# A change to a kernel

A Trainium2 kernel in raw Bass. Each change is traced through the code before it is run; then its result is given, and at the end why.

## The inputs

From the reference program:

~~~python
kernel_name = 'mk_rec_standalone_d1_rec_r8_b161b8'
~~~

The reference program's inputs, by name, type and shape:

~~~text
r_goby_idx: int32 [2048]
r_is_indel: int32 [2048]
r_matches_ref: int32 [2048]
r_from_seq: int32 [2048, 64]
r_to_seq: int32 [2048, 64]
r_count_fwd: int32 [2048]
r_count_rev: int32 [2048]
r_nwf_numbers: int32 [11, 2048, 32]
r_nwf_freqs: int32 [11, 2048, 32]
L0_rec_goby_emb: float32 [100, 4]
L0_rec_bool_emb: float32 [2, 2]
L0_rec_count_emb: float32 [12500, 5]
L0_rec_base_emb: float32 [85, 6]
L0_rec_seq_Wx: float32 [6, 256]
L0_rec_seq_Wh: float32 [64, 256]
L0_rec_seq_b: float32 [256]
L0_rec_nwf_num_emb: float32 [6, 1000, 4]
L0_rec_nwf_freq_emb: float32 [6, 1000, 4]
L0_rec_nwf_Wx: float32 [6, 8, 32]
L0_rec_nwf_Wh: float32 [6, 8, 32]
L0_rec_nwf_b: float32 [6, 32]
L0_rec_reduce_W: float32 [234, 64]
L0_rec_reduce_b: float32 [64]
~~~

## The kernel

This version passes the check below.

~~~python
from contextlib import ExitStack
import numpy as np
import concourse.bass as bass
from concourse import mybir
F32 = mybir.dt.float32
BF16 = mybir.dt.bfloat16
I32 = mybir.dt.int32
I16 = mybir.dt.int16
ALU = mybir.AluOpType
ACT = mybir.ActivationFunctionType
P = 128
B = 2048
SLOTS = B // P
LANES = P
SEQ_T, NWF_T = 64, 32
SEQ_H, SEQ_E, VOCAB = 64, 6, 85
NWF_H, NWF_E, NWF_ROWS = 8, 8, 1000
FEATURES = 11
COLS = FEATURES * LANES
SETS = [(0, 2), (2, 2), (4, 2), (6, 2), (8, 1), (9, 2)]
NSETS = len(SETS)
OUT = 64
CH = 512
CELLS = []
for _r in range(NWF_T + 1):
    for _p in range(2):
        if _r < NWF_T:
            CELLS += [("seq", 2 * _r + _p, 0), ("seq", 2 * _r + _p, 1)]
        if _r:
            CELLS.append(("nwf", _r - 1, _p))
NCELLS = len(CELLS)
NUMBER = {x: n for n, x in enumerate(CELLS)}
NWF_AT = [(0, 512), (1024, 192)]
SEGMENTS = [([(0, 0, 256), (1, 256, 256)], [(2, 0, 256), (3, 256, 256)]),
            ([(4, 0, 128), (5, 128, 64)], [(5, 0, 192)])]
GATES = [(2, ACT.Tanh), (0, ACT.Sigmoid), (1, ACT.Sigmoid), (3, ACT.Sigmoid)]
FORGET = 2
PAIRS = []
for _m, (_f, _n) in enumerate(SETS):
    if _n == 2:
        PAIRS += [[(_ty, _m, (0, 1)), (_ty, _m, (2, 3))] for _ty in range(2)]
    else:
        PAIRS.append([(_ty, _m, (0, 1, 2, 3)) for _ty in range(2)])
NPAIRS = len(PAIRS)
ALL_PAIRS = NPAIRS * NWF_T
SET_LAST = [max(j for j, pair in enumerate(PAIRS) if pair[0][1] == m) for m in range(NSETS)]
STORED = [[0, 1, 2, 3, 5, 4], [4, 0, 1, 2, 3, 5]]
def set_at(ty, m):
    return sum(SETS[k][1] for k in STORED[ty][:STORED[ty].index(m)])
def stored_pair(j):
    ty, m, quads = PAIRS[j][0]
    return (FEATURES * ty + set_at(ty, m)) // 2
PAIRS_AT = [[] for _ in CELLS]
SETS_AT = [[] for _ in CELLS]
for _r in range(NWF_T):
    _j = NPAIRS * _r
    _share = [3, 3, 3, 2] if _r == 0 else [2, 2, 2, 2, 2, 1]
    _first = NUMBER["seq", 2 * _r, 0]
    for _k, _n in enumerate(_share):
        PAIRS_AT[_first + _k] = list(range(_j, _j + _n))
        _j += _n
        SETS_AT[_first + _k + 1] += [(_r, m) for m in range(NSETS)
                                     if _j - _n <= NPAIRS * _r + SET_LAST[m] < _j]
AHEAD, X_RING = 2, 3
LOW_RING, HIGH_RING, HOT_RING, KEPT_RING = 3, 4, 2, 4
def later_seq(n):
    kind, step, k = CELLS[n]
    s = 2 * step + k + AHEAD
    return s if kind == "seq" and s < 2 * SEQ_T else None
LAST = NCELLS - 1
LAST_SEQ = NUMBER["seq", SEQ_T - 1, 1]
USES = [("sx", _s) for _s in range(AHEAD)]
for _n in range(NCELLS):
    USES += [("x", _r, _m) for _r, _m in SETS_AT[_n]]
    USES += [("gate", _n, 0), ("gate", _n, 1), ("gate", _n, 3)]
    if later_seq(_n) is not None:
        USES.append(("sx", later_seq(_n)))
    if _n == LAST_SEQ + 1:
        USES.append(("small",))
USE = {x: n for n, x in enumerate(USES)}
LOW_BASE, LOW_BITS = 128.0, 0x4300
HIGH_BASE, HIGH_BITS = 2.0, 0x4000
SMALL_DIMS = 19
REST = FEATURES * NWF_H + SMALL_DIMS
X_ROWS = 9 * SEQ_E
C_ID, C_RED, C_DIAG, C_LOW, C_HIGH, C_SEQ, C_XP, C_BP, C_ALL = 0, 128, 192, 256, 257, 258, 259, 262, 265
def at_least(eng, sem, value):
    if value > 0:
        eng.wait_ge(sem, value)
def build(nc, goby_idx, is_indel, matches_ref, from_seq, to_seq, count_fwd, count_rev, numbers, freqs,
          goby_emb, bool_emb, count_emb, base_emb, seq_Wx, seq_Wh, seq_b, num_emb, freq_emb,
          nwf_Wx, nwf_Wh, nwf_b, reduce_W, reduce_b, consts, out):
    ctx = ExitStack()
    with ctx:
        def sb(name, shape, dt, stack=ctx):
            return stack.enter_context(nc.sbuf_tensor(name, shape, dt))
        def sem(name):
            return ctx.enter_context(nc.semaphore(name))
        low_dram = nc.dram_tensor("low_digits", [NWF_T, 2 * FEATURES, 4, CH], BF16, kind="Internal").ap()
        high_dram = nc.dram_tensor("high_digits", [NWF_T, FEATURES, 4, 2, CH], BF16, kind="Internal").ap()
        tok_dram = nc.dram_tensor("seq_tokens", [SEQ_T, SLOTS // 2, 2, 2, LANES], BF16, kind="Internal").ap()
        h_dram = nc.dram_tensor("last_h", [SLOTS, NWF_H, COLS], F32, kind="Internal").ap()
        cst = sb("cst", [P, C_ALL], F32)
        seq_wh = sb("seq_wh", [P, 4, SEQ_H], F32)
        seq_wx = sb("seq_wx", [P, 4, SEQ_H], BF16)
        seq_out_w = sb("seq_out_w", [P, OUT], F32)
        nwf_w = sb("nwf_w", [P, 2, NSETS, 4, 64], F32)
        nwf_bias = sb("nwf_bias", [P, NSETS * 4, 8, 8], BF16)
        ones = sb("ones", [P, CH], BF16)
        tab = sb("tab", [P, 3, 2 * NSETS, 32], BF16)
        seq_tab = sb("seq_tab", [P, 64], BF16)
        rest_w = sb("rest_w", [REST, OUT], F32)
        small_rows = sb("small_rows", [P, SLOTS, 32], F32)
        few_idx = sb("few_idx", [P, 5, SLOTS], I32)
        nwf_rows = sb("nwf_rows", [P, NSETS * 4, 8], F32)
        bias_f = sb("bias_f", [P, NSETS * 32], F32)
        prep = ExitStack()
        nidx = FEATURES * SLOTS * NWF_T
        nwf_in = [sb(f"nwf_in{k}", [P, nidx], I32, prep) for k in range(2)]
        seq_in = [sb(f"seq_in{k}", [P, SLOTS * SEQ_T], I32, prep) for k in range(2)]
        near = sb("near", [P, nidx], I16, prep)
        wrap = sb("wrap", [P, nidx], I16, prep)
        dig = [sb(f"dig{k}", [P, nidx], BF16, prep) for k in range(2)]
        turned = [sb(f"turned{k}", [P, nidx], BF16, prep) for k in range(2)]
        ident_bf = sb("ident_bf", [P, P], BF16, prep)
        NT = 2 * NSETS + 1
        tab_f = sb("tab_f", [P, NT, 32], F32, prep)
        tab_r = sb("tab_r", [P, NT, 32], F32, prep)
        tab_p = sb("tab_p", [P, 3, NT, 32], BF16, prep)
        XB = 4 * SEQ_H + NSETS * 32
        xb_f = sb("xb_f", [P, XB], F32, prep)
        xb_r = sb("xb_r", [P, XB], F32, prep)
        xb_p = sb("xb_p", [P, 3, XB], BF16, prep)
        xb_s = sb("xb_s", [P, XB], F32, prep)
        xb_t = sb("xb_t", [P, XB], F32, prep)
        few_in = sb("few_in", [P, 5, SLOTS], I32, prep)
        few_f = sb("few_f", [P, 5, SLOTS], F32, prep)
        tp = [prep.enter_context(nc.psum_tensor(f"tp{n}", [P, 4, LANES], BF16)) for n in range(4)]
        s_cst = sem("s_cst")
        s_few = sem("s_few")
        s_in = [sem(f"s_in{k}") for k in range(4)]
        s_zero = sem("s_zero")
        s_weights = sem("s_weights")
        s_rows = sem("s_rows")
        s_tables = sem("s_tables")
        s_late = sem("s_late")
        s_gather = sem("s_gather")
        s_few_idx = sem("s_few_idx")
        s_small_set = sem("s_small_set")
        s_digits = sem("s_digits")
        s_turned = sem("s_turned")
        s_evicted = sem("s_evicted")
        s_stored = [sem(f"s_stored{k}") for k in range(2)]
        s_chain = sem("s_chain")
        PASSES = [(0, "seq"), (1, "seq"), (2, "low"), (2, "high"), (3, "low"), (3, "high")]
        GROUPS = [2] * 2 + [FEATURES] * 4
        STORES = [2] * 2 + [4, 8] * 2
        groups_before = [sum(GROUPS[:n]) for n in range(len(PASSES) + 1)]
        def stores_before(n):
            return sum(STORES[m] for m in range(n) if m % 2 == n % 2)
        def turned_at(n, grp):
            flat = turned[n % 2][:, :]
            if n < 2:
                return flat[:, grp * CH:(grp + 1) * CH].rearrange("p (q l) -> p q l", q=4)
            ty, m = PASSES[n][0] - 2, [m for m, (f, count) in enumerate(SETS) if f <= grp < f + count][0]
            at, count = set_at(ty, m) * CH, SETS[m][1]
            return flat[:, at:at + count * CH].rearrange("p (q i l) -> p q i l", q=4, i=count)[:, :, grp - SETS[m][0], :]
        def store_pass(sp, n):
            k, kind = PASSES[n]
            half = turned[n % 2]
            sp.wait_ge(s_evicted, groups_before[n + 1])
            if kind == "seq":
                for odd in range(2):
                    sp.dma_start(tok_dram[:, :, k, odd, :], half[64 * odd:64 * odd + 64, 0:8 * LANES]
                                 .rearrange("p (h l) -> p h l", h=8)).then_inc(s_stored[n % 2], 16)
            else:
                for r in range(4):
                    rows = half[32 * r:32 * r + 32, :]
                    if kind == "low":
                        sp.dma_start(low_dram[:, FEATURES * (k - 2):FEATURES * (k - 1), r, :],
                                     rows.rearrange("p (u c) -> p u c", c=CH)).then_inc(s_stored[n % 2], 16)
                        continue
                    whole, one, pairs = (0, 10, 0) if k == 2 else (1, 0, 6)
                    sp.dma_start(high_dram[:, pairs:pairs + 5, r, :, :].rearrange("t j u c -> t j (u c)"),
                                 rows[:, whole * CH:(whole + 10) * CH].rearrange("p (j c) -> p j c", j=5)
                                 ).then_inc(s_stored[n % 2], 16)
                    sp.dma_start(high_dram[:, 5, r, k - 2, :], rows[:, one * CH:(one + 1) * CH]
                                 ).then_inc(s_stored[n % 2], 16)
        weight_dmas, row_dmas, table_dmas, late_dmas = [], [], [], []
        for base in (0, 64):
            weight_dmas.append((seq_wh[base:base + 64, :, :].rearrange("p g u -> p (g u)"), seq_Wh))
            for n in range(9):
                weight_dmas.append((xb_f[base + SEQ_E * n:base + SEQ_E * (n + 1), 0:4 * SEQ_H], seq_Wx))
            weight_dmas.append((xb_f[base + X_ROWS:base + X_ROWS + 3, 0:4 * SEQ_H],
                                seq_b[None, :].to_broadcast([3, 4 * SEQ_H])))
            weight_dmas.append((xb_f[base:base + 3, 4 * SEQ_H:XB],
                                nwf_b.rearrange("m g -> (m g)")[None, :].to_broadcast([3, NSETS * 32])))
        for s in range(8):
            for base, w in ((0, nwf_Wh), (64, nwf_Wx)):
                row_dmas.append((nwf_rows[base + 8 * s:base + 8 * s + 8, :, :].rearrange(
                    "p (m g) u -> p m (g u)", m=NSETS), w.rearrange("m d c -> d m c")))
        for ty, src in enumerate((num_emb, freq_emb)):
            for m in range(NSETS):
                t = tab_f[:, 2 * m + ty, :].rearrange("p (a d) -> p a d", d=4)
                table_dmas.append((t[:, 0:7, :], src[m, 0:7 * P, :].rearrange("(a b) d -> b a d", b=P)))
                table_dmas.append((t[0:NWF_ROWS - 7 * P, 7, :], src[m, 7 * P:NWF_ROWS, :]))
        table_dmas.append((tab_f[0:VOCAB, 2 * NSETS, 0:SEQ_E], base_emb))
        for at, src in ((0, reduce_W[146:234, :]), (88, reduce_W[0:8, :]), (96, reduce_W[136:146, :]),
                        (106, reduce_b[None, :])):
            late_dmas.append((rest_w[at:at + src.shape[0], :], src))
        late_dmas.append((seq_out_w[:, :], reduce_W[8:136, :]))
        def gather_small(pool, places):
            for n, s in places:
                table = (goby_emb, bool_emb, bool_emb, count_emb, count_emb)[n]
                at, width = ((0, 4), (4, 2), (6, 2), (8, 5), (13, 5))[n]
                nc.gpsimd.indirect_dma_start(
                    out=small_rows[:, s, at:at + width], out_offset=None, in_=table,
                    in_offset=bass.IndirectOffsetOnAxis(ap=few_idx[:, n, s:s + 1], axis=0)).then_inc(s_gather, 16)
        SMALL = [(n, s) for n in range(5) for s in range(SLOTS)]
        EARLY = 36
        LATE = 4
        with nc.Block() as block:
            @block.sync
            def _(sp):
                for n, src in enumerate((goby_idx, is_indel, matches_ref, count_fwd, count_rev)):
                    sp.dma_start(few_in[:, n, :], src.rearrange("(b s) -> b s", s=SLOTS)).then_inc(s_few, 16)
                for k, src in enumerate((from_seq, to_seq)):
                    sp.dma_start(seq_in[k][:, :], src.rearrange("(b s) t -> b (s t)", s=SLOTS)).then_inc(s_in[k], 16)
                sp.dma_start(cst[:, :], consts).then_inc(s_cst, 16)
                for k, src in enumerate((numbers, freqs)):
                    sp.dma_start(nwf_in[k][:, :].rearrange("p (j c) -> p j c", j=FEATURES),
                                 src.rearrange("j (b s) t -> b j (s t)", s=SLOTS)).then_inc(s_in[2 + k], 16)
                for n in range(2):
                    store_pass(sp, n)
                sp.wait_ge(s_zero, 1)
                for dst, src in table_dmas:
                    sp.dma_start(dst, src).then_inc(s_tables, 16)
                for dst, src in weight_dmas:
                    sp.dma_start(dst, src).then_inc(s_weights, 16)
                store_pass(sp, 2)
                store_pass(sp, 3)
                for dst, src in row_dmas:
                    sp.dma_start(dst, src).then_inc(s_rows, 16)
                store_pass(sp, 4)
                store_pass(sp, 5)
                for n in range(2):
                    sp.wait_ge(s_stored[n], 16 * stores_before(len(PASSES) + n))
                sp.wait_ge(s_rows, 16 * len(row_dmas))
            @block.scalar
            def _(act):
                for n, (k, kind) in enumerate(PASSES):
                    if n >= 2:
                        act.wait_ge(s_stored[n % 2], 16 * stores_before(n))
                    for grp in range(GROUPS[n]):
                        at = groups_before[n] + grp
                        act.wait_ge(s_turned, at + 1)
                        nc.scalar.copy(turned_at(n, grp), tp[at % 4][:, :, :]).then_inc(s_evicted, 1)
            @block.gpsimd
            def _(pool):
                nc.gpsimd.memset(small_rows[:, :, :], 0.0).then_inc(s_small_set, 1)
                pool.wait_ge(s_small_set, 1)
                nc.gpsimd.memset(small_rows[:, :, 18:19], 1.0).then_inc(s_small_set, 1)
                nc.gpsimd.memset(ones[:, :], 1.0)
                pool.wait_ge(s_small_set, 2)
                pool.wait_ge(s_few_idx, 1)
                gather_small(pool, SMALL[:EARLY])
            @block.vector
            def _(dve):
                chain = [0]
                def link(ins):
                    chain[0] += 1
                    ins.then_inc(s_chain, 1)
                    dve.wait_ge(s_chain, chain[0])
                nc.vector.memset(tab_f[:, :, :], 0.0)
                nc.vector.memset(seq_tab[:, :], 0.0)
                nc.vector.memset(xb_f[:, :], 0.0).then_inc(s_zero, 1)
                def in_range(near, wrap, src, rows):
                    link(nc.vector.tensor_scalar(near, src, float(-rows), float(rows - 1), ALU.max, ALU.min))
                    link(nc.vector.tensor_scalar(wrap, near, 0.0, float(rows), ALU.is_lt, ALU.mult))
                    link(nc.vector.tensor_tensor(near, near, wrap, ALU.add))
                dve.wait_ge(s_few, 16 * 5)
                for n, rows in enumerate((100, 2, 2, 12500, 12500)):
                    in_range(few_f[:, n, :], few_idx[:, n, :], few_in[:, n, :], rows)
                nc.vector.tensor_copy(few_idx[:, :, :], few_f[:, :, :]).then_inc(s_few_idx, 1)
                dve.wait_ge(s_cst, 16)
                link(nc.vector.tensor_copy(ident_bf[:, :], cst[:, C_ID:C_ID + P]))
                for n, (k, kind) in enumerate(PASSES):
                    w = SLOTS * SEQ_T if k < 2 else nidx
                    if kind != "high":
                        dve.wait_ge(s_in[k], 16)
                        in_range(near[:, 0:w], wrap[:, 0:w], seq_in[k][:, :] if k < 2 else nwf_in[k - 2][:, :],
                                 VOCAB if k < 2 else NWF_ROWS)
                    if n >= 2:
                        dve.wait_ge(s_turned, groups_before[n - 1])
                    if kind == "seq":
                        last = nc.vector.tensor_copy(dig[n % 2][:, 0:w], near[:, 0:w])
                    else:
                        mask, bits = (127, LOW_BITS) if kind == "low" else (7 << 7, HIGH_BITS)
                        last = nc.vector.tensor_scalar(dig[n % 2][:, 0:w].bitcast(I16), near[:, 0:w], mask, bits,
                                                       ALU.bitwise_and, ALU.bitwise_or)
                    last.then_inc(s_digits, 1)
                    dve.wait_ge(s_digits, n + 1)
                def in_parts(parts, left, rest):
                    for part in range(3):
                        link(nc.vector.tensor_copy(parts(part), left))
                        if part < 2:
                            link(nc.vector.tensor_tensor(rest, left, parts(part), ALU.subtract))
                        left, rest = rest, left
                dve.wait_ge(s_tables, 16 * len(table_dmas))
                in_parts(lambda part: tab_p[:, part, :, :], tab_f[:, :, :], tab_r[:, :, :])
                nc.vector.tensor_copy(tab[:, :, :, :], tab_p[:, :, 0:2 * NSETS, :])
                for j in range(3):
                    nc.vector.tensor_copy(
                        seq_tab[:, 3 * SEQ_E * j:3 * SEQ_E * (j + 1)].rearrange("p (i d) -> p i d", i=3),
                        tab_p[:, :, 2 * NSETS, 0:SEQ_E])
                nc.vector.memset(seq_tab[:, X_ROWS:X_ROWS + 3], 1.0)
                dve.wait_ge(s_weights, 16 * len(weight_dmas))
                in_parts(lambda part: xb_p[:, part, :], xb_f[:, :], xb_r[:, :])
                for at, n, mask in ((0, 4 * SEQ_H, C_XP), (4 * SEQ_H, NSETS * 32, C_BP)):
                    cols = slice(at, at + n)
                    link(nc.vector.tensor_scalar(xb_s[:, cols], xb_p[:, 0, cols], cst[:, mask:mask + 1], None, ALU.mult))
                    link(nc.vector.scalar_tensor_tensor(out=xb_t[:, cols], in0=xb_p[:, 1, cols],
                                                        scalar=cst[:, mask + 1:mask + 2], in1=xb_s[:, cols],
                                                        op0=ALU.mult, op1=ALU.add))
                    link(nc.vector.scalar_tensor_tensor(out=xb_s[:, cols], in0=xb_p[:, 2, cols],
                                                        scalar=cst[:, mask + 2:mask + 3], in1=xb_t[:, cols],
                                                        op0=ALU.mult, op1=ALU.add))
                nc.vector.tensor_copy(seq_wx[:, :, :].rearrange("p g u -> p (g u)"), xb_s[:, 0:4 * SEQ_H])
                nc.vector.tensor_copy(bias_f[:, :], xb_s[:, 4 * SEQ_H:XB])
            @block.tensor
            def _(pe):
                for n in range(len(PASSES)):
                    pe.wait_ge(s_digits, n + 1)
                    for grp in range(GROUPS[n]):
                        at = groups_before[n] + grp
                        if at >= 4:
                            pe.wait_ge(s_evicted, at - 3)
                        for q in range(4):
                            block_at = (4 * grp + q) * P
                            last = nc.tensor.transpose(tp[at % 4][:, q, :], dig[n % 2][:, block_at:block_at + P],
                                                       ident_bf[:, :])
                        last.then_inc(s_turned, 1)
        prep.close()
        work = ExitStack()
        seq_h = sb("seq_h", [P, 2, 3, CH], F32, work)
        nwf_h = [sb(f"nwf_h{k}", [P, 3, w], F32, work) for k, (_, w) in enumerate(NWF_AT)]
        seq_c = sb("seq_c", [P, 2, 2 * CH], F32, work)
        nwf_c = [sb(f"nwf_c{k}", [P, 2 * w], F32, work) for k, (_, w) in enumerate(NWF_AT)]
        nwf_x = sb("nwf_x", [P, 2, COLS], F32, work)
        seq_x = sb("seq_x", [P, X_RING, 2, CH], BF16, work)
        tok = sb("tok", [P, 2, 4 * CH], BF16, work)
        seq_hot = sb("seq_hot", [P, 2, 4 * CH], BF16, work)
        low = sb("low", [P, LOW_RING, 2, 4 * CH], BF16, work)
        high = sb("high", [P, HIGH_RING, 2, CH], BF16, work)
        hot = sb("hot", [P, HOT_RING, 2, 4 * CH], BF16, work)
        kept = sb("kept", [P, KEPT_RING, 2, CH], F32, work)
        gates = {g: sb(f"gate{g}", [P, 2, 2 * CH], F32, work) for g in (0, 1, 3)}
        ig = sb("ig", [P, 2, 2 * CH], F32, work)
        tanh_c = sb("tanh_c", [P, 2, 2 * CH], F32, work)
        end = low[:, :, :, :].rearrange("p a b c -> p (a b c)").bitcast(F32)
        y_at, rest_at = 4 * LANES, 4 * LANES + SLOTS * OUT
        small = end[:, 0:y_at]
        y = end[:, y_at:rest_at].rearrange("b (s o) -> b s o", s=SLOTS)
        rest = end[0:REST, rest_at:rest_at + B].rearrange("k (s b) -> k s b", s=SLOTS)
        ab = [work.enter_context(nc.psum_tensor(f"ab{n}", [P, 2, CH], F32)) for n in range(2)]
        f_ps = work.enter_context(nc.psum_tensor("f_ps", [P, 2, CH], F32))
        e_ps = work.enter_context(nc.psum_tensor("e_ps", [P, 2, CH], F32))
        tok_here = [sem(f"tok_here{n}") for n in range(2)]
        seq_hot_ready = sem("seq_hot_ready")
        ab_ready = sem("ab_ready")
        ab_done = sem("ab_done")
        f_ready = sem("f_ready")
        f_done = sem("f_done")
        low_here = [sem(f"low_here{n}") for n in range(LOW_RING)]
        high_here = [sem(f"high_here{n}") for n in range(HIGH_RING)]
        hot_ready = sem("hot_ready")
        looked_up = sem("looked_up")
        kept_ready = sem("kept_ready")
        ig_ready = sem("ig_ready")
        c_scaled = sem("c_scaled")
        c_ready = sem("c_ready")
        tanh_ready = sem("tanh_ready")
        h_ready = sem("h_ready")
        h_swapped = {("seq", 0): sem("h_swapped_s0"), ("seq", 1): sem("h_swapped_s1"),
                     ("nwf", 0): sem("h_swapped_n0"), ("nwf", 1): sem("h_swapped_n1")}
        state_set = sem("state_set")
        nwf_w_ready = sem("nwf_w_ready")
        h_in_dram = [sem(f"h_in_dram{c}") for c in range(2)]
        rest_here = sem("rest_here")
        y_summed = sem("y_summed")
        y_ready = sem("y_ready")
        y_stored = sem("y_stored")
        def width(n):
            kind, _, k = CELLS[n]
            return CH if kind == "seq" else NWF_AT[k][1]
        def h_blocks(n):
            kind, _, k = CELLS[n]
            return seq_h[:, k, :, :] if kind == "seq" else nwf_h[k][:, :, :]
        def c_of(n):
            kind, _, k = CELLS[n]
            return seq_c[:, k, :] if kind == "seq" else nwf_c[k][:, :]
        def begin_use(pe, what):
            at_least(pe, ab_done, USE[what] - 1)
            return ab[USE[what] % 2]
        def ab_is_done(eng, what):
            at_least(eng, ab_done, USE[what] + 1)
        def load_tokens(sp, s):
            step, k = divmod(s, 2)
            at_least(sp, seq_hot_ready, s - 1)
            sp.dma_start(tok[:, s % 2, :],
                         tok_dram[step:step + 1, 4 * k:4 * k + 4, :, :, :].rearrange("t h z o l -> t (h z o l)")
                         .to_broadcast([P, 4 * CH])).then_inc(tok_here[s % 2], 16)
        def seq_compare(dve, s):
            at_least(dve, tok_here[s % 2], 16 * (s // 2 + 1))
            if s >= 2:
                at_least(dve, ab_ready, USE["sx", s - 2] + 1)
            nc.vector.tensor_scalar(seq_hot[:, s % 2, :], tok[:, s % 2, :], cst[:, C_SEQ:C_SEQ + 1], None,
                                    ALU.is_equal).then_inc(seq_hot_ready, 1)
        def seq_lookup(pe, s):
            at_least(pe, seq_hot_ready, s + 1)
            to = begin_use(pe, ("sx", s))
            view = seq_hot[:, s % 2, :].rearrange("p (q h z l) -> p q h z l", q=2, h=2, z=2)
            for q in range(2):
                for z in range(2):
                    last = nc.tensor.matmul(to[64 * z:64 * z + 64, q, :], seq_tab[:, :], view[:, q, :, z, :],
                                            start=True, stop=True)
            last.then_inc(ab_ready, 1)
        def seq_store_x(act, s):
            act.wait_ge(ab_ready, USE["sx", s] + 1)
            nc.scalar.copy(seq_x[:, s % X_RING, :, :], ab[USE["sx", s] % 2][:, :, :]).then_inc(ab_done, 1)
        def load_pair(sp, p):
            step, j = divmod(p, NPAIRS)
            k = stored_pair(j)
            at_least(sp, hot_ready, p - LOW_RING + 1)
            sp.dma_start(low[:, p % LOW_RING, :, :],
                         low_dram[step:step + 1, 2 * k:2 * k + 2, :, :].rearrange("t u r c -> t u (r c)")
                         .to_broadcast([P, 2, 4 * CH])).then_inc(low_here[p % LOW_RING], 16)
            at_least(sp, kept_ready, p - HIGH_RING + 1)
            for g in range(4):
                sp.dma_start(high[32 * g:32 * g + 32, p % HIGH_RING, :, :].rearrange("p u c -> p (u c)"),
                             high_dram[step, k, g:g + 1, :, :].rearrange("g u c -> g (u c)")
                             .to_broadcast([32, 2 * CH])).then_inc(high_here[p % HIGH_RING], 16)
        def compare_pair(dve, p):
            at_least(dve, low_here[p % LOW_RING], 16 * (p // LOW_RING + 1))
            at_least(dve, looked_up, p - HOT_RING + 1)
            nc.vector.tensor_scalar(hot[:, p % HOT_RING, :, :].rearrange("p u c -> p (u c)"),
                                    low[:, p % LOW_RING, :, :].rearrange("p u c -> p (u c)"),
                                    cst[:, C_LOW:C_LOW + 1], None, ALU.is_equal).then_inc(hot_ready, 1)
        def look_up(pe, p):
            at_least(pe, hot_ready, p + 1)
            at_least(pe, kept_ready, p)
            for i, (ty, m, _) in enumerate(PAIRS[p % NPAIRS]):
                for part in range(3):
                    for g in range(4):
                        last = nc.tensor.matmul(e_ps[32 * g:32 * g + 32, i, :], tab[:, part, 2 * m + ty, :],
                                                hot[:, p % HOT_RING, i, g * CH:(g + 1) * CH],
                                                start=(part == 0), stop=(part == 2))
            last.then_inc(looked_up, 1)
        def keep_wanted(dve, p):
            at_least(dve, high_here[p % HIGH_RING], 4 * 16 * (p // HIGH_RING + 1))
            at_least(dve, looked_up, p + 1)
            if p >= KEPT_RING:
                r, j = divmod(p - KEPT_RING, NPAIRS)
                dve.wait_ge(ab_ready, USE["x", r, PAIRS[j][0][1]] + 1)
            nc.vector.scalar_tensor_tensor(out=kept[:, p % KEPT_RING, :, :].rearrange("p u c -> p (u c)"),
                                           in0=high[:, p % HIGH_RING, :, :].rearrange("p u c -> p (u c)"),
                                           scalar=cst[:, C_HIGH:C_HIGH + 1],
                                           in1=e_ps[:, :, :].rearrange("p u c -> p (u c)"),
                                           op0=ALU.is_equal, op1=ALU.mult).then_inc(kept_ready, 1)
        def set_input(pe, r, m):
            first, last_pair = SET_LAST[m] - (SETS[m][1] == 2), SET_LAST[m]
            at_least(pe, kept_ready, NPAIRS * r + last_pair + 1)
            to = begin_use(pe, ("x", r, m))
            n = SETS[m][1] * LANES
            units = [(ty, k, q, p, i) for p in range(first, last_pair + 1)
                     for i, (ty, _, quads) in enumerate(PAIRS[p]) for k, q in enumerate(quads)]
            for ty, k, q, p, i in units:
                last = nc.tensor.matmul(to[32 * q:32 * q + 32, 0, 0:n], cst[:, C_RED + 32 * ty:C_RED + 32 * ty + 32],
                                        kept[:, (NPAIRS * r + p) % KEPT_RING, i, k * n:(k + 1) * n],
                                        start=(ty == 0), stop=(ty == 1))
            last.then_inc(ab_ready, 1)
        def store_x(act, r, m):
            f, count = SETS[m]
            what = ("x", r, m)
            act.wait_ge(ab_ready, USE[what] + 1)
            nc.scalar.copy(nwf_x[:, r % 2, f * LANES:(f + count) * LANES],
                           ab[USE[what] % 2][:, 0, 0:count * LANES]).then_inc(ab_done, 1)
        def gate(pe, n, g):
            kind, step, k = CELLS[n]
            place = GATES[g][0]
            h = h_blocks(n)
            if g == 0:
                if kind == "seq":
                    ab_is_done(pe, ("sx", 2 * step + k))
                else:
                    ab_is_done(pe, ("x", step, 3 if k == 0 else 5))
                if step:
                    at_least(pe, h_ready, NUMBER[kind, step - 1, k] + 1)
                    at_least(pe, h_swapped[kind, k], 32 * step)
            if g == FORGET:
                at_least(pe, c_ready, n)
                bank = f_ps
            else:
                bank = begin_use(pe, ("gate", n, g))
            def tiles(lhs, rhs_p, rhs_q, cols_p, cols_q, start, stop):
                for block, rhs, cols, swap in ((0, rhs_p, cols_p, 0), (1, rhs_q, cols_q, 1)):
                    if rhs is None:
                        continue
                    for half in range(2):
                        rows = slice(64 * half, 64 * half + 64)
                        to = 64 * (half ^ swap)
                        last = nc.tensor.matmul(bank[to:to + 64, block, cols], lhs(half, block), rhs(rows),
                                                start=start, stop=stop)
                return last
            if kind == "seq":
                x = seq_x[:, (2 * step + k) % X_RING, :, :]
                every = slice(0, CH)
                tiles(lambda half, block: seq_wx[64 * half:64 * half + 64, place, :],
                      lambda rows: x[rows, 0, :], lambda rows: x[rows, 1, :], every, every, True, False)
                last = tiles(lambda half, block: seq_wh[64 * half:64 * half + 64, place, :],
                             lambda rows: h[rows, 0, :], lambda rows: h[rows, 2, :], every, every, False, True)
            else:
                at, w = NWF_AT[k]
                x = nwf_x[:, step % 2, :]
                ps, qs = SEGMENTS[k]
                for i in range(max(len(ps), len(qs))):
                    both = [s[i] if i < len(s) else None for s in (ps, qs)]
                    cols = [slice(s[1], s[1] + s[2]) if s else None for s in both]
                    def of(view, block):
                        if both[block] is None:
                            return None
                        return lambda rows: view(rows, block, both[block][1], both[block][2])
                    def bias_rhs(rows, block, a, c):
                        return ones[rows, 0:c]
                    def x_rhs(rows, block, a, c):
                        return x[rows, at + w * block + a:at + w * block + a + c]
                    def h_rhs(rows, block, a, c):
                        return h[rows, 2 * block, a:a + c]
                    tiles(lambda half, block: nwf_bias[64 * half:64 * half + 64, 4 * both[block][0] + place, :, :]
                          .rearrange("p s u -> p (s u)"),
                          of(bias_rhs, 0), of(bias_rhs, 1), cols[0], cols[1], True, False)
                    tiles(lambda half, block: nwf_w[64 * half:64 * half + 64, 1 - half, both[block][0], place, :],
                          of(x_rhs, 0), of(x_rhs, 1), cols[0], cols[1], False, False)
                    last = tiles(lambda half, block: nwf_w[64 * half:64 * half + 64, half, both[block][0], place, :],
                                 of(h_rhs, 0), of(h_rhs, 1), cols[0], cols[1], False, True)
            last.then_inc(f_ready if g == FORGET else ab_ready, 1)
        def activate(act, n, g):
            w = width(n)
            what = ("gate", n, g)
            act.wait_ge(ab_ready, USE[what] + 1)
            at_least(act, h_ready if g == 3 else ig_ready, n - 1)
            nc.scalar.activation(gates[g][:, n % 2, 0:2 * w].rearrange("p (b c) -> p b c", b=2),
                                 ab[USE[what] % 2][:, :, 0:w], GATES[g][1]).then_inc(ab_done, 1)
        def activate_f(act, n):
            w = width(n)
            act.wait_ge(f_ready, n + 1)
            nc.scalar.activation(f_ps[:, :, 0:w], f_ps[:, :, 0:w], GATES[FORGET][1]).then_inc(f_done, 1)
        def input_product(pool, n):
            w = 2 * width(n)
            ab_is_done(pool, ("gate", n, 1))
            at_least(pool, c_ready, n - 1)
            nc.gpsimd.tensor_tensor(ig[:, n % 2, 0:w], gates[0][:, n % 2, 0:w], gates[1][:, n % 2, 0:w],
                                    ALU.mult).then_inc(ig_ready, 1)
        def by_blocks(view, n):
            return view.rearrange("p (b c) -> p b c", b=2)
        def scale_c(dve, n):
            w = width(n)
            if n == 0:
                dve.wait_ge(state_set, 1)
            dve.wait_ge(f_done, n + 1)
            nc.vector.tensor_tensor(f_ps[:, :, 0:w], by_blocks(c_of(n), n), f_ps[:, :, 0:w],
                                    ALU.mult).then_inc(c_scaled, 1)
        def add_c(dve, n):
            w = width(n)
            dve.wait_ge(c_scaled, n + 1)
            dve.wait_ge(ig_ready, n + 1)
            nc.vector.tensor_tensor(by_blocks(c_of(n), n), by_blocks(ig[:, n % 2, 0:2 * w], n), f_ps[:, :, 0:w],
                                    ALU.add).then_inc(c_ready, 1)
        def tanh_of(act, n):
            w = 2 * width(n)
            at_least(act, c_ready, n + 1)
            at_least(act, h_ready, n - 1)
            nc.scalar.activation(tanh_c[:, n % 2, 0:w], c_of(n), ACT.Tanh).then_inc(tanh_ready, 1)
        def new_h(pool, n):
            w = 2 * width(n)
            at_least(pool, tanh_ready, n + 1)
            ab_is_done(pool, ("gate", n, 3))
            nc.gpsimd.tensor_tensor(h_blocks(n)[:, 0:2, :].rearrange("p b c -> p (b c)"),
                                    gates[3][:, n % 2, 0:w], tanh_c[:, n % 2, 0:w], ALU.mult).then_inc(h_ready, 1)
        def swap_h(sp, n):
            kind, _, k = CELLS[n]
            sp.wait_ge(h_ready, n + 1)
            for half in range(2):
                sp.dma_start(h_blocks(n)[64 * half:64 * half + 64, 2, :],
                             h_blocks(n)[64 - 64 * half:128 - 64 * half, 1, :]).then_inc(h_swapped[kind, k], 16)
        def place_nwf_w(dve, z, part):
            src = slice(64 * part, 64 * part + 64)
            row = 64 * (part ^ z)
            nc.vector.tensor_tensor(
                nwf_w[row:row + 64, z, :, :, :].rearrange("p m g (s u) -> p (m g) s u", u=8),
                nwf_rows[src, :, None, :].to_broadcast([64, NSETS * 4, 8, 8]),
                cst[src, None, C_DIAG:C_DIAG + 64].rearrange("p o (s u) -> p o s u", u=8)
                .to_broadcast([64, NSETS * 4, 8, 8]), ALU.mult).then_inc(nwf_w_ready, 1)
        def load_later(sp, p):
            if p < ALL_PAIRS:
                load_pair(sp, p)
        def regroup_h(queue, part):
            kind, step, k = "nwf", NWF_T - 1, part
            at, w = NWF_AT[k]
            queue.wait_ge(h_ready, NUMBER[kind, step, k] + 1)
            queue.wait_ge(h_swapped[kind, k], 32 * NWF_T)
            for block in range(2):
                queue.dma_start(h_dram[:, :, at + w * block:at + w * (block + 1)].rearrange("s u c -> (s u) c"),
                                nwf_h[k][:, 2 * block, :]).then_inc(h_in_dram[k], 16)
            queue.wait_ge(h_in_dram[k], 32)
            for j in range(at // LANES, (at + 2 * w) // LANES):
                queue.dma_start(rest[NWF_H * j:NWF_H * j + NWF_H, :, :],
                                h_dram[:, :, j * LANES:(j + 1) * LANES].rearrange("s u b -> u s b")
                                ).then_inc(rest_here, 16)
        with nc.Block() as block:
            @block.sync
            def _(sp):
                for s in range(2):
                    load_tokens(sp, s)
                for p in range(LOW_RING):
                    load_pair(sp, p)
                for dst, src in late_dmas:
                    sp.dma_start(dst, src).then_inc(s_late, 16)
                for s in range(2, 4):
                    load_tokens(sp, s)
                for n in range(NCELLS):
                    if n >= 2:
                        swap_h(sp, n - 2)
                    for p in PAIRS_AT[n]:
                        load_later(sp, p + LOW_RING)
                    s = later_seq(n)
                    if s is not None and s + 2 < 2 * SEQ_T:
                        load_tokens(sp, s + 2)
                swap_h(sp, LAST - 1)
                swap_h(sp, LAST)
                ab_is_done(sp, ("small",))
                for s in range(4):
                    sp.dma_start(rest[FEATURES * NWF_H:REST, s::4, :],
                                 small[32 * s:32 * s + SMALL_DIMS, :].rearrange("d (q b) -> d q b", q=4)
                                 ).then_inc(rest_here, 16)
                for part in range(2):
                    regroup_h(sp, part)
                for z in range(2):
                    sp.wait_ge(y_ready, z + 1)
                    sp.dma_start(out.rearrange("(b s) o -> b s o", s=SLOTS)[:, 8 * z:8 * z + 8, :],
                                 y[:, 8 * z:8 * z + 8, :]).then_inc(y_stored, 16)
                sp.wait_ge(y_stored, 32)
            @block.vector
            def _(dve):
                nc.vector.tensor_copy(nwf_bias[:, :, :, :],
                                      bias_f[:, :].rearrange("p (c u) -> p c u", u=8)[:, :, None, :]
                                      .to_broadcast([P, NSETS * 4, 8, 8])).then_inc(nwf_w_ready, 1)
                for s in range(AHEAD):
                    seq_compare(dve, s)
                compare_pair(dve, 0)
                for n in range(NCELLS):
                    if n < 4:
                        place_nwf_w(dve, *divmod(n, 2))
                    pairs = PAIRS_AT[n]
                    for p in pairs[:-1]:
                        keep_wanted(dve, p)
                        compare_pair(dve, p + 1)
                    if len(pairs) == 1:
                        keep_wanted(dve, pairs[0])
                    if pairs and pairs[-1] + 1 < ALL_PAIRS:
                        compare_pair(dve, pairs[-1] + 1)
                    if later_seq(n) is not None:
                        seq_compare(dve, later_seq(n))
                    if len(pairs) > 1:
                        keep_wanted(dve, pairs[-1])
                    scale_c(dve, n)
                    add_c(dve, n)
                for z in range(2):
                    dve.wait_ge(y_summed, z + 1)
                    nc.vector.tensor_scalar(y[:, 8 * z:8 * z + 8, :].rearrange("b s o -> b (s o)"), e_ps[:, z, :],
                                            0.0, None, ALU.max).then_inc(y_ready, 1)
            @block.gpsimd
            def _(pool):
                nc.gpsimd.memset(seq_h[:, :, :, :], 0.0)
                nc.gpsimd.memset(seq_c[:, :, :], 0.0)
                for k in range(2):
                    nc.gpsimd.memset(nwf_h[k][:, :, :], 0.0)
                    last = nc.gpsimd.memset(nwf_c[k][:, :], 0.0)
                last.then_inc(state_set, 1)
                for n in range(NCELLS):
                    if later_seq(n) is not None:
                        pool.wait_ge(seq_hot_ready, later_seq(n) + 1)
                    input_product(pool, n)
                    if n:
                        new_h(pool, n - 1)
                    gather_small(pool, SMALL[EARLY + LATE * n:EARLY + LATE * (n + 1)])
                new_h(pool, LAST)
            @block.scalar
            def _(act):
                for s in range(AHEAD):
                    seq_store_x(act, s)
                for n in range(NCELLS):
                    for r, m in SETS_AT[n]:
                        store_x(act, r, m)
                    activate(act, n, 0)
                    if n:
                        tanh_of(act, n - 1)
                    activate(act, n, 1)
                    activate_f(act, n)
                    activate(act, n, 3)
                    if later_seq(n) is not None:
                        seq_store_x(act, later_seq(n))
                    if n == LAST_SEQ + 1:
                        act.wait_ge(ab_ready, USE[("small",)] + 1)
                        act.wait_ge(hot_ready, ALL_PAIRS)
                        nc.scalar.copy(small, ab[USE[("small",)] % 2][:, 0, :]).then_inc(ab_done, 1)
                tanh_of(act, LAST)
            @block.tensor
            def _(pe):
                for s in range(AHEAD):
                    seq_lookup(pe, s)
                pe.wait_ge(state_set, 1)
                for n in range(NCELLS):
                    if n == NUMBER["nwf", 0, 0]:
                        pe.wait_ge(nwf_w_ready, 5)
                    pairs = PAIRS_AT[n]
                    for p in pairs[:1]:
                        look_up(pe, p)
                    for r, m in SETS_AT[n]:
                        set_input(pe, r, m)
                    gate(pe, n, 0)
                    for p in pairs[1:-1]:
                        look_up(pe, p)
                    gate(pe, n, 1)
                    gate(pe, n, FORGET)
                    if len(pairs) > 1:
                        look_up(pe, pairs[-1])
                    gate(pe, n, 3)
                    if later_seq(n) is not None:
                        seq_lookup(pe, later_seq(n))
                    if n == LAST_SEQ + 1:
                        pe.wait_ge(s_gather, 16 * len(SMALL))
                        to = begin_use(pe, ("small",))
                        rows = small_rows[:, :, :].rearrange("b s d -> b (s d)")
                        for q in range(4):
                            last = nc.tensor.transpose(to[:, 0, q * LANES:(q + 1) * LANES], rows[:, q * P:(q + 1) * P],
                                                       cst[:, C_ID:C_ID + P])
                        last.then_inc(ab_ready, 1)
                y_ps = [e_ps[:, z, :].rearrange("b (s o) -> b s o", s=8) for z in range(2)]
                pe.wait_ge(s_late, 16 * len(late_dmas))
                pe.wait_ge(h_ready, LAST_SEQ + 1)
                for k in range(2):
                    pe.wait_ge(h_swapped["seq", k], 32 * SEQ_T)
                for s in range(SLOTS):
                    k, block, at = s // 8, 2 * (s % 8 // 4), s % 4 * LANES
                    nc.tensor.matmul(y_ps[s // 8][:, s % 8, :], seq_h[:, k, block, at:at + LANES], seq_out_w[:, :],
                                     start=(s % 8 == 0), stop=False, skip_group_check=True)
                pe.wait_ge(rest_here, 16 * (4 + FEATURES))
                for s in range(SLOTS):
                    last = nc.tensor.matmul(y_ps[s // 8][:, s % 8, :], rest[:, s, :], rest_w[:, :],
                                            start=False, stop=(s % 8 == 7), skip_group_check=True)
                    if s % 8 == 7:
                        last.then_inc(y_summed, 1)
        work.close()
def constants():
    c = np.zeros((P, C_ALL), np.float32)
    c[:, C_ID:C_ID + P] = np.eye(P, dtype=np.float32)
    p = np.arange(P)
    quarter, high, dim = p // 32, (p % 32) // 4, p % 4
    for ty in range(2):
        c[p, C_RED + 32 * ty + 8 * quarter + 4 * ty + dim] = 1.0
    c[:, C_DIAG:C_DIAG + 64] = (p[:, None] % 64) // 8 == np.arange(64)[None, :] // 8
    c[:, C_LOW] = LOW_BASE + p
    c[:, C_HIGH] = HIGH_BASE * 2.0 ** high
    c[:, C_SEQ] = np.where(p < VOCAB, p, -1)
    row = p % 64
    for j in range(3):
        c[:, C_XP + j] = (row // (3 * SEQ_E) == j) * (row < X_ROWS) + (row == X_ROWS + j)
        c[:, C_BP + j] = row == j
    return c
_INS = ["r_goby_idx", "r_is_indel", "r_matches_ref", "r_from_seq", "r_to_seq", "r_count_fwd", "r_count_rev",
        "r_nwf_numbers", "r_nwf_freqs", "L0_rec_goby_emb", "L0_rec_bool_emb", "L0_rec_count_emb",
        "L0_rec_base_emb", "L0_rec_seq_Wx", "L0_rec_seq_Wh", "L0_rec_seq_b", "L0_rec_nwf_num_emb",
        "L0_rec_nwf_freq_emb", "L0_rec_nwf_Wx", "L0_rec_nwf_Wh", "L0_rec_nwf_b", "L0_rec_reduce_W",
        "L0_rec_reduce_b"]
def kernel(**inputs):
    import concourse.bacc as bacc
    from concourse.bass_utils import run_bass_kernel_spmd
    nc = bacc.Bacc("TRN2", target_bir_lowering=False, num_devices=1)
    arrays, args = {}, []
    for name in _INS:
        a = np.ascontiguousarray(inputs[name])
        arrays[f"in_{name}"] = a
        args.append(nc.dram_tensor(f"in_{name}", a.shape, mybir.dt.from_np(a.dtype), kind="ExternalInput").ap())
    c = constants()
    arrays["in_consts"] = c
    args.append(nc.dram_tensor("in_consts", c.shape, F32, kind="ExternalInput").ap())
    args.append(nc.dram_tensor("out_y", (B, OUT), F32, kind="ExternalOutput").ap())
    build(nc, *args)
    r = run_bass_kernel_spmd(nc, [arrays], core_ids=[0])
    return r.results[0]["out_y"]
~~~

## The check

Each version is built for the chip and then run in the instruction-level simulator with its race detector on. The run must end, and the outputs must be finite and agree with the reference within bounds. A version can fail by a data race, a semaphore race, a deadlock, NaN or inf, wrong values, a read of memory that it has not written, or a refusal by the build. The simulator fills memory that was never written with NaN and refuses most reads of bytes that still belong to an earlier tile.

## Change 1, to the kernel above

~~~diff
--- before.py
+++ after.py
@@ -62,7 +62,7 @@
         SETS_AT[_first + _k + 1] += [(_r, m) for m in range(NSETS)
                                      if _j - _n <= NPAIRS * _r + SET_LAST[m] < _j]
 AHEAD, X_RING = 2, 3
-LOW_RING, HIGH_RING, HOT_RING, KEPT_RING = 3, 4, 2, 4
+LOW_RING, HIGH_RING, HOT_RING, KEPT_RING = 4, 5, 2, 4
 def later_seq(n):
     kind, step, k = CELLS[n]
     s = 2 * step + k + AHEAD
@@ -587,11 +587,11 @@
             ab_is_done(pool, ("gate", n, 3))
             nc.gpsimd.tensor_tensor(h_blocks(n)[:, 0:2, :].rearrange("p b c -> p (b c)"),
                                     gates[3][:, n % 2, 0:w], tanh_c[:, n % 2, 0:w], ALU.mult).then_inc(h_ready, 1)
-        def swap_h(sp, n):
+        def swap_h(act, n):
             kind, _, k = CELLS[n]
-            sp.wait_ge(h_ready, n + 1)
+            act.wait_ge(h_ready, n + 1)
             for half in range(2):
-                sp.dma_start(h_blocks(n)[64 * half:64 * half + 64, 2, :],
+                act.dma_start(h_blocks(n)[64 * half:64 * half + 64, 2, :],
                              h_blocks(n)[64 - 64 * half:128 - 64 * half, 1, :]).then_inc(h_swapped[kind, k], 16)
         def place_nwf_w(dve, z, part):
             src = slice(64 * part, 64 * part + 64)
@@ -629,15 +629,11 @@
                 for s in range(2, 4):
                     load_tokens(sp, s)
                 for n in range(NCELLS):
-                    if n >= 2:
-                        swap_h(sp, n - 2)
                     for p in PAIRS_AT[n]:
                         load_later(sp, p + LOW_RING)
                     s = later_seq(n)
                     if s is not None and s + 2 < 2 * SEQ_T:
                         load_tokens(sp, s + 2)
-                swap_h(sp, LAST - 1)
-                swap_h(sp, LAST)
                 ab_is_done(sp, ("small",))
                 for s in range(4):
                     sp.dma_start(rest[FEATURES * NWF_H:REST, s::4, :],
@@ -700,6 +696,8 @@
                 for s in range(AHEAD):
                     seq_store_x(act, s)
                 for n in range(NCELLS):
+                    if 2 <= n < 6:
+                        swap_h(act, n - 2)
                     for r, m in SETS_AT[n]:
                         store_x(act, r, m)
                     activate(act, n, 0)
@@ -707,6 +705,8 @@
                         tanh_of(act, n - 1)
                     activate(act, n, 1)
                     activate_f(act, n)
+                    if n >= 6:
+                        swap_h(act, n - 2)
                     activate(act, n, 3)
                     if later_seq(n) is not None:
                         seq_store_x(act, later_seq(n))
@@ -714,7 +714,9 @@
                         act.wait_ge(ab_ready, USE[("small",)] + 1)
                         act.wait_ge(hot_ready, ALL_PAIRS)
                         nc.scalar.copy(small, ab[USE[("small",)] % 2][:, 0, :]).then_inc(ab_done, 1)
+                swap_h(act, LAST - 1)
                 tanh_of(act, LAST)
+                swap_h(act, LAST)
             @block.tensor
             def _(pe):
                 for s in range(AHEAD):
~~~

### Trace

1. The hunks, in order.
   - Constants: `LOW_RING` 3 to 4 and `HIGH_RING` 4 to 5. This touches `low`, `high`, `low_here`, `high_here`, the initial loads, the lookahead of `load_later` and the `end` view over `low`.
   - `swap_h`: the queue parameter is renamed from `sp` to `act`. Same SBUF blocks, same `h_ready` wait, same `h_swapped` increments.
   - Sync loop: `swap_h(sp, n - 2)` and the two tail swaps are removed.
   - Scalar loop: `swap_h(act, n - 2)` is added at the top for `2 <= n < 6`.
   - Scalar loop: for `n >= 6` it is added between `activate_f(act, n)` and `activate(act, n, 3)`.
   - Scalar tail: `swap_h(act, LAST - 1)` goes before `tanh_of(act, LAST)`, and `swap_h(act, LAST)` after it.

2. Space: does the larger ring fit?
   - The persistent tensors, in bytes per partition: 1060 + 1024 + 512 + 256 + 12288 + 3072 + 1024 + 2304 + 128 + 256 + 2048 + 320 + 768 + 768 = 25828.
   - The work tensors: `seq_h` 12288, `nwf_h` 6144 + 2304, `seq_c` 8192, `nwf_c` 4096 + 1536, `nwf_x` 11264, `seq_x` 6144, `tok` 8192, `seq_hot` 8192, `low` 4·2·2048·2 = 32768, `high` 5·2·512·2 = 10240, `hot` 16384, `kept` 16384, gates 24576, `ig` 8192, `tanh_c` 8192. The sum is 185088.
   - The total is 210916. The Trainium skill's SBUF page gives about 208 KiB usable on trn2, which is about 212,800. That leaves about 1,900 bytes, tight but within the limit. The preparation tensors are closed before the work tensors open.

3. Is the `low` ring still ordered with four slots?
   - `load_pair` waits `at_least(sp, hot_ready, p - LOW_RING + 1)`. Pair 4 reuses slot 0 after `hot_ready` 1, which is the compare of pair 0. That compare itself waited for `low_here[0]` at 16. The next increment of the slot's semaphore therefore follows the wait that needed the earlier one.
   - A middle pair, p = 100, uses slot 0 and waits `hot_ready` 97, the compare of pair 96 in slot 0. Its compare waits 16·26, and pairs 0, 4, ..., 100 are 26 loads. This closes.

4. Is the `high` ring ordered with five slots?
   - Pair 5 waits `kept_ready` 1, so pair 0 has been read. `keep_wanted` waits 64·(p // 5 + 1), matching four DMAs of 16 per load.
   - Lookahead: at `PAIRS_AT` entry p the load is p + 4, which waits `hot_ready` p + 1 and `kept_ready` p. Neither depends on that load. `load_later` stops at `ALL_PAIRS`. This closes.

5. Does `end` still fit, and is it free?
   - `low` as F32 has 8192 elements per partition, and `end` needs 512 + 1024 + 2048 = 3584. `act.wait_ge(hot_ready, ALL_PAIRS)` precedes the copy into `small`, and `ab_is_done(sp, ("small",))` precedes the DMAs into `rest`. This closes.

6. Does removing the swaps leave Sync's loads unordered?
   - The removed waits were on `h_ready`. Token loads carry their own `at_least(sp, seq_hot_ready, s - 1)`, and pair loads carry the waits of steps 3 and 4. `regroup_h` waits `h_ready` and `h_swapped` itself. This closes.

7. Are the swap DMAs legal and ordered on Scalar?
   - They are plain SBUF copies of the same dtype, and the skill's DMA page allows HWDGE issue from ACT.
   - Each waits `h_ready` n + 1. `new_h(n)` comes after `ab_is_done(pool, ("gate", n, 3))` and after `tanh_ready`, so PE's reads of the old block 2 for cell n are over. The next reader waits on `h_swapped`. No new race appears.

8. Is any swap issued too late for its reader? `gate` with g == 0 waits `at_least(pe, h_swapped[kind, k], 32 * step)`. The distance between cells with the same kind and k must be taken from `CELLS`.
   - r = 0 gives cells 0 to 3: seq(0,0), seq(0,1), seq(1,0), seq(1,1). Cells 4 and 5 are seq(2,0) and seq(2,1). The distance is 2, so cell n needs swap n − 2. For n = 2 to 5 the swap stands at the top of Scalar's iteration, before `activate(act, n, 0)`.
   - Its `h_ready` n − 1 comes from Pool's iteration n − 1, after `input_product(n - 1)`. That needs gate (n − 1, 1) and tanh n − 2, both issued in Scalar's iteration n − 1. No cycle here.

9. The first late swaps. Cell 6 is nwf(0,0), step 0, with no wait. Cell 7 is seq(3,0) and needs swap 4, issued in Scalar's iteration 6. Cell 8 needs swap 5, issued in iteration 7. The late swap n − 2 waits `h_ready` n − 1, the same value that `activate(act, n, 3)` already waits for, so it adds no new dependency there.

10. A middle group: each r from 1 to 31 has six cells, with seq cells three apart and nwf cells six apart. Swap n − 3 was issued in iteration n − 1. This closes.

11. The end: there are 4 + 31·6 + 2 = 192 cells, so `LAST` = 191. Group r = 31 ends with seq(63,0) at 187, seq(63,1) at 188 and nwf(30,1) at 189. Group r = 32 has only nwf(31,0) at 190 and nwf(31,1) at 191.
   - Cell 190 needs nwf(30,0), cell 186, swapped in iteration 188. This is fine.
   - Cell 191 needs nwf(30,1), cell 189, which is only two cells earlier. PE waits `h_swapped["nwf", 1]` >= 32·31 = 992. Each swap adds 32, so steps 0 to 29 give 960 and the last 32 must come from `swap_h(act, 189)`.

12. Where is `swap_h(act, 189)` issued? It is in Scalar's iteration n = 191, under `if n >= 6`, after `activate(act, 191, 0)`. That activation runs `act.wait_ge(ab_ready, USE[what] + 1)` for ("gate", 191, 0), and `ab_ready` is raised by the last matmul of `gate(pe, 191, 0)`, which stands behind the wait for 992.
   - Could another queue issue that swap? Sync's swaps are gone, and the tail calls cover only 190 and 191. PE waits for Scalar and Scalar waits for PE. The cycle holds on every schedule.

13. Weighing: the rings, the views and the swap's own ordering close, and space fits narrowly. A build refusal over space is the smaller risk. The early placement covers the distance-2 cells at the start but not the single distance-2 cell at the end. The forecast is a deadlock in cell 191, with PE stopped at `h_swapped` 960 of 992 and Scalar stopped at `activate(act, 191, 0)`.

Verdict before the run: it deadlocks (chance of passing: 3 in 100).

### Result

The version deadlocked.

~~~text
DeadlockException: Deadlock detected!
simulate(): machine quiescent with 6 timeline(s) still parked — deadlock:
  Core 0: ACT waits for PE, PE waits for ACT.
  Core 0: ACT is stuck at I-12620 (EventSemaphore, just before kernel.py:552): ab_ready (Sem123) is 894 and must be >= 895. PE I-35241 (Matmult, kernel.py:512) would add 1, but comes 18 instructions after I-35223, where PE is stuck; 2 more instructions would add to it.
  Core 0: PE is stuck at I-35223 (EventSemaphore, just before kernel.py:512): h_swapped_n1 (Sem147) is 960 and must be >= 992. ACT I-12631 (DMACopy, kernel.py:594) would add 16, but comes 7 instructions after I-12620, where ACT is stuck; 3 more instructions would add to it.
  Core 0: PL is stuck at I-8736 (EventSemaphore, just before kernel.py:562): ab_done (Sem124) is 894 and must be >= 896. ACT I-12621 (Activation, kernel.py:552) would add 1, but comes 1 instruction after I-12620, where ACT is stuck; 2 more instructions would add to it.
  Core 0: SP is stuck at I-3491 (EventSemaphore, just before kernel.py:613): h_ready (Sem143) is 190 and must be >= 191. PL I-8740 (TensorTensor, kernel.py:588) would add 1, but comes 3 instructions after I-8736, where PL is stuck; 1 more instruction would add to it.
  Core 0: DVE is stuck at I-7320 (TensorTensor, kernel.py:571): f_done (Sem126) is 191 and must be >= 192. ACT I-12629 (Activation, kernel.py:557) would add 1, but comes 6 instructions after I-12620, where ACT is stuck.
~~~

## Trying a fix

Steps 11 and 12 found it: PE's `h_swapped_n1` stands at 960 of 992 and ACT's `ab_ready` at 894 of 895, in cell 191. The repair must issue `swap_h(act, 189)` before `activate(act, 191, 0)`, leaving the other late swaps where they are.

~~~diff
--- before.py
+++ after.py
@@ -697,5 +697,5 @@
                     seq_store_x(act, s)
                 for n in range(NCELLS):
-                    if 2 <= n < 6:
+                    if 2 <= n < 6 or n == LAST:
                         swap_h(act, n - 2)
                     for r, m in SETS_AT[n]:
@@ -706,5 +706,5 @@
                     activate(act, n, 1)
                     activate_f(act, n)
-                    if n >= 6:
+                    if 6 <= n < LAST:
                         swap_h(act, n - 2)
                     activate(act, n, 3)
~~~

Swap 189 now waits `h_ready` 190 at the top of iteration 191. Pool's `new_h(189)` needs only gate (190, 1), tanh 189 and gate (189, 3), all issued by Scalar earlier, so no cycle returns. Each swap is still issued once, keeping `h_swapped` totals at 992 and 1024. Space is unchanged. The tail was never reached, so a race there could still show, but `regroup_h` waits `h_ready` and `h_swapped`. Chance of passing: 93 in 100.

The patched version passed the check.

The run confirms that the cycle is gone and the check found no second fault behind it; the patched version was not run on a chip. The patch cures the fault and gives up nothing of the change: gate (191, 0) already needed swap 189, so waiting `h_ready` 190 first adds no order. Putting every late swap at the top of its iteration would also break the cycle, by the argument of step 8; that form was not run.

Corrections: "needs only" omits `c_ready` 189 through `input_product(190)`, which is harmless because `tanh_of(act, 189)` already waits for `c_ready` 190. 992 is cell 191's threshold, no total: the totals are 1024 for each nwf half and 2048 for each seq half. "The tail was never reached" is wrong for Sync: its message shows it waiting for `h_ready` 191, the first wait of `regroup_h`, after it had issued its four copies from `small` into `rest`.

## Why change 1 failed

The code decides it: an engine's stream passes its waits in order, so a DMA that feeds a matmul cannot stand behind a wait for that matmul's result on the same engine. Before the change Sync issued the swaps, and no wait of Scalar stood ahead of them there. A chip would hang too: the Trainium skill's page on debugging hangs lists unsatisfiable semaphore waits as a cause.

The trace in hindsight. The forecast was right. Steps 11 and 12 decided it: the distance of two between cells 189 and 191, then the place of the swap behind `activate(act, 191, 0)`.

The words "seq cells three apart" in step 10 hold for each seq half inside a six-cell group, whose order is seq, seq, nwf, seq, seq, nwf, and from one such group to the next. The first such group reaches back only two cells, from 4 to 2 and from 5 to 3, and step 8 covers those.

The build ran, so it is settled that the tensors of step 2 fit for the builder; the patched version's pass supports the ring counts of steps 3 and 4.

To carry over. When work that another engine needs, such as a DMA that feeds a matmul, moves onto an engine that also waits for something made from it, directly or through other engines, check for every iteration, the irregular first and last ones included, that the work is issued before that wait.
